# A change to a kernel

A Trainium2 kernel in raw Bass. Each change is traced through the code before it is run; then its result is given, and at the end why.

## The inputs

From the reference program:

~~~python
kernel_name = 'mk_metaformer_d2_conv_nchw1024_r4_d5f992'
~~~

The reference program's inputs, by name, type and shape:

~~~text
x: float32 [4, 256, 24, 24]
L0_conv_global_token: float32 [1, 1, 64]
L0_conv_in_proj_w: float32 [256, 64]
L0_conv_conv_w: float32 [128, 4]
L0_conv_conv_b: float32 [128]
L0_conv_x_proj_w: float32 [36, 128]
L0_conv_dt_proj_w: float32 [128, 4]
L0_conv_dt_proj_b: float32 [128]
L0_conv_A_log: float32 [128, 16]
L0_conv_D: float32 [128]
L0_conv_out_proj_w: float32 [64, 128]
L0_ffn_gate_w: float32 [8, 256]
L0_ffn_w1: float32 [8, 1024, 256]
L0_ffn_w2: float32 [8, 256, 1024]
L1_conv_global_token: float32 [1, 1, 64]
L1_conv_in_proj_w: float32 [256, 64]
L1_conv_conv_w: float32 [128, 4]
L1_conv_conv_b: float32 [128]
L1_conv_x_proj_w: float32 [36, 128]
L1_conv_dt_proj_w: float32 [128, 4]
L1_conv_dt_proj_b: float32 [128]
L1_conv_A_log: float32 [128, 16]
L1_conv_D: float32 [128]
L1_conv_out_proj_w: float32 [64, 128]
L1_ffn_gate_w: float32 [8, 256]
L1_ffn_w13_weight: float32 [8, 1024, 256]
L1_ffn_w2_weight: float32 [8, 256, 512]
~~~

## The kernel

This version passes the check below. Parts that the changes do not touch are left out, as marked.

~~~python
from contextlib import ExitStack, contextmanager
import concourse.bass as bass
from concourse import mybir
F32 = mybir.dt.float32
BF16 = mybir.dt.bfloat16
U32 = mybir.dt.uint32
ALU = mybir.AluOpType
ACT = mybir.ActivationFunctionType
AX = mybir.AxisListType.X
P = 128
BATCH, SIDE = 4, 24
PIX = SIDE * SIDE
TOK = BATCH * PIX
ROWS = 4
PT = ROWS * SIDE
T = 4 * PT
NT = TOK // PT
TPB = PIX // PT
N = 16
TAPS = 4
E = 8
Q = 4
QW = P // Q
# ... lines 24 to 27 left out
PAD = 2
IMG = PAD + 2 * PIX
EXP_LN, SILU = "natural_log_exp_and_others", "silu_and_others"
PACK = {}
# ... lines 32 to 34 left out
    PACK[_name] = (_at, _at + _w)
# ... lines 36 to 38 left out
def semaphores(nc):
    made = []
    def new(name):
        made.append(nc.alloc_semaphore(name))
        return made[-1]
    yield new
    nc.clear_and_free_semaphores(made)
    nc.all_engine_barrier()
def wait(eng, sem, count):
    if isinstance(count, int) and count <= 0:
        return
    eng.wait_ge(sem, count)
def tile_pairs(eng, body):
    body(0)
    with eng.Fori(1, NT // 2 - 1) as p:
# ... lines 54 to 161 stand in the diff
    def relu():
        nc.scalar.activation(s["r"], ps, ACT.Relu, bias=bias).then_inc(sem["relu"], 1)
    def decayed():
        act.wait_ge(sem["abs"], k + 1)
        nc.scalar.activation(s["e"], s["a"], ACT.Exp, scale=-1.0).then_inc(sem["e"], 1)
    def plus_one():
        act.wait_ge(sem["e"], k + 1)
        nc.scalar.activation(s["f"], s["e"], ACT.Identity, bias=1.0).then_inc(sem["f"], 1)
    def minus_one():
        act.wait_ge(sem["f"], k + 1)
        nc.scalar.activation(s["g"], s["f"], ACT.Identity, bias=-1.0).then_inc(sem["g"], 1)
    def log():
# ... lines 174 to 180 stand in the diff
        return wp[0:rows, a:b]
    w_z = par("in_z").rearrange("p (j d) -> p j d", j=2)
    w_out = par("out").rearrange("p (j c) -> p j c", j=2)
    w_b = par("brep").rearrange("p (k m) -> p k m", k=Q)
    FOLDS = ((0, 1, 0), (1, 1, 1), (2, 0, 0), (3, 0, 1), (4, 0, 2))
    with ExitStack() as ctx:
        new = ctx.enter_context(semaphores(nc))
        def sb(name, shape, dt=F32):
            return ctx.enter_context(nc.sbuf_tensor(f"{L}_{name}", shape, dt))
        sem = {k: new(f"{L}_{k}") for k in
               ("u_in z_in u zs bc dt_in bc_out abs relu e f g l dt dt_out w b dbu dbu_p da scan first carry hc skip y yz "
                "out res").split()}
        tsem = {k: new(f"{L}_tok_{k}") for k in ("abs", "relu", "e", "f", "g", "l", "sum", "w")}
        s_tok, s_fold, s_negA, s_zero = new(f"{L}_tok"), new(f"{L}_fold"), new(f"{L}_negA"), new(f"{L}_zero")
        s_gate = new(f"{L}_gate")
# ... lines 196 to 204 left out
        carry = sb("carry", [P, N])
        tok = sb("tok", [P, 16])
        ln_one = sb("ln_one", [P, 2])
        u = sb("u", [P, 2, T])
        zs = sb("zs", [P, 2, T])
        sp = {k: sb("sp_" + k, [P, T]) for k in "arefgl"}
# ... lines 211 to 214 left out
        h = sb("h", [P, 3, N, T + 1])
        hc = h[:, 2, :, 0:T]
# ... lines 217 to 222 stand in the diff
        def da(c):
            at = 1024 * (c // 2 % 2) + (RESET + 1 if c % 2 == 0 else 512 + 1)
# ... lines 225 to 235 left out
        def column(t, img, back):
            return Xn[:, bass.ds(t * (T // 2) + img * PAD + (PAD - back), T // 2)]
# ... lines 238 to 245 stand in the diff
                if 0 in which:
                    wait(pe, sem["w"], t)
                    wait(pe, sem["dt_out"], t)
                for k in which:
                    g, j, back = FOLDS[k]
                    mm = nc.tensor.matmul(ua_ps[:, j * (T // 2):(j + 1) * (T // 2)], fold[:, g, :],
                                          column(t, img, back), start=(k in (0, 2)), stop=(k in (1, 4)))
                if 4 in which:
                    mm.then_inc(sem["u_in"], 1)
            def z_in(t, img):
                for j in range(2):
                    mm = nc.tensor.matmul(zb_ps[:, j * (T // 2):(j + 1) * (T // 2)], w_z[:, j, :],
# ... lines 258 to 265 left out
            def add_relu(t):
                pe.wait_ge(sem["relu"], t + 1)
                nc.tensor.matmul(ua_ps, ident[:], sp["r"][:], start=True, stop=False)
            def add_log(t):
                pe.wait_ge(sem["e"], t + 1)
                nc.tensor.matmul(ua_ps, ident[:], sp["e"][:], start=False, stop=False)
                pe.wait_ge(sem["g"], t + 1)
                nc.tensor.matmul(ua_ps, minus[:], sp["g"][:], start=False, stop=False)
                pe.wait_ge(sem["l"], t + 1)
                nc.tensor.matmul(ua_ps, ident[:], sp["l"][:], start=False, stop=True).then_inc(sem["dt"], 1)
            def spread_b(t, r, k):
                wait(pe, sem["dbu"], 3 * t + k)
                nc.tensor.matmul(b_ps, w_b[:, k, :], u[:, r, :], start=True, stop=True).then_inc(sem["b"], 1)
# ... lines 279 to 282 left out
            def sum_y(t, r, k):
                pe.wait_ge(sem["hc"], Q * t + k + 1)
                for g in range(Q):
                    mm = nc.tensor.matmul(y_ps[g * QW:(g + 1) * QW, :], same[:, 0:QW], hc[:, Q * k + g, :],
                                          start=False, stop=(k == Q - 1))
                mm.then_inc(sem["y"], 1)
            def project_out(t):
                pe.wait_ge(sem["yz"], t + 1)
                x = X[:, :, bass.ds(t * PT, PT)].rearrange("p i (h w) -> p h i w", w=SIDE)
                nc.tensor.matmul(zb_ps[:, 0:T // 2].rearrange("p (h i w) -> p h i w", i=2, w=SIDE), ident[:], x,
                                 start=True, stop=False)
                for j in range(2):
# ... lines 295 to 328 stand in the diff
                spread_b(t, r, 1)
                if more == 2:
# ... lines 331 to 370 left out
        def _(act):
# ... lines 372 to 396 left out
            def steps(t):
                return softplus_heads(nc, act, sem, heads, ua_ps, par("dt_b"), t)
# ... lines 399 to 410 left out
            def carry(r, p, groups):
# ... lines 412 to 415 left out
                else:
                    q = p + 1
                    last = h[:, 2 - (q % (TPB // 2) + 1) // 2, Q * k0:Q * k1, T] if isinstance(q, int) else \
# ... lines 419 to 433 stand in the diff
            nc.scalar.preload_act_table_set(EXP_LN)
            dt_head(0)
# ... lines 436 to 456 stand in the diff
                for j in range(J):
                    if j == J - 1 and more == 2:
                        for step in steps(t + 2)[3:]:
# ... lines 460 to 490 left out
        def _(dve):
# ... lines 492 to 495 left out
                    wait(dve, sem["carry"], 2 * t - 3)
                wait(dve, sem["hc"], Q * (t - 2) + k + 1)
                if k == 2:
                    wait(dve, sem["carry"], 2 * t - 3)
# ... lines 500 to 503 left out
            def scan(t, r, j):
# ... lines 505 to 511 left out
                    wait(dve, sem["carry"], 2 * t - 1)
                if j == 2 * (Q - 1):
                    wait(dve, sem["carry"], 2 * t)
                nc.vector.tensor_tensor_scan(h_pair(r, j), da_pair(j), h_pair(r, j), 0.0, ALU.mult, ALU.add
                                             ).then_inc(sem["scan"], 1)
            def times_u(t, r, before):
                dve.wait_ge(sem["dt_out"], t + 1)
                for s, count in before:
                    wait(dve, s, count)
                nc.vector.scalar_tensor_tensor(out=dw[:, 1, :], in0=ua_ps, scalar=ln_one[:, 1:2], in1=u[:, r, :],
                                               op0=ALU.add, op1=ALU.mult).then_inc(sem["w"], 1)
            def gate(t, r):
                dve.wait_ge(sem["y"], Q * t + Q)
# ... lines 525 to 550 stand in the diff
            dve.wait_ge(sem["first"], 2)
            def tile(t, r, p, last):
# ... lines 553 to 571 left out
        def _(pool):
# ... lines 573 to 579 left out
            def times_b(t, r, p, k):
# ... lines 581 to 584 left out
                wait(pool, sem["carry"], 2 * t - 5 + k)
                g = 1 if k == 2 else 0
# ... lines 587 to 593 stand in the diff
            pool.wait_ge(s_negA, 4)
            nc.gpsimd.tensor_tensor(tok[:, 10:11], q["l"], ln_one[:, 1:2], ALU.add).then_inc(tsem["sum"], 1)
            pool.wait_ge(tsem["sum"], 2)
            nc.gpsimd.tensor_tensor(q["e"], q["a"], tok[:, 10:11], ALU.add).then_inc(tsem["sum"], 1)
            pool.wait_ge(tsem["relu"], 1)
            pool.wait_ge(tsem["sum"], 3)
            nc.gpsimd.tensor_tensor(tok[:, 8:9], q["e"], q["r"], ALU.add).then_inc(tsem["sum"], 1)
            pool.wait_ge(tsem["sum"], 4)
            nc.gpsimd.tensor_tensor(tok[:, 9:10], tok[:, 8:9], tok[:, 0:1], ALU.mult).then_inc(tsem["sum"], 1)
# ... lines 603 to 608 stand in the diff
                times_b(t, r, p, 3)
                for k in range(1, Q):
# ... lines 611 to 617 left out
        def _(sp_):
            def count(v):
                return v if isinstance(v, int) else sp_.to_reg(v)
            def send(t, r, p):
# ... lines 622 to 633 left out
                wait(sp_, sem["dbu"], by_b)
                wait(sp_, sem["dbu_p"], by_b_p)
# ... lines 636 to 638 left out
                sp_.wait_ge(s_cb_row[r], there)
                wait(sp_, sem["hc"], mixed)
                for n in range(Q):
                    sp_.dma_start(cbq[n * QW:(n + 1) * QW, r].rearrange("p k t -> p (k t)"),
                                  cb_rows[r, n].unsqueeze(0).to_broadcast([QW, QR * T])).then_inc(s_cb[r], 16)
# ... lines 644 to 650 stand in the diff
D = 256
KD = (KT + 1) // 2
class Chain:
    def __init__(self, eng, sem):
        self.eng, self.sem, self.n = eng, sem, 0
    def __call__(self, ins):
        self.n += 1
        ins.then_inc(self.sem, 1)
        self.eng.wait_ge(self.sem, self.n)
def keep_warm(nc, m, n):
    for _ in range(n):
        nc.tensor.matmul(m["ps"][:, 4, :], m["ident"][:], m["X"][:, 0, 0:512], start=True, stop=True)
BELOW = -3.0e38
WIDE = D + E
# ... lines 665 to 667 left out
def route(nc, m, L, gate, grouped, eps, loads):
    ps, iota, X, wp = m["ps"], m["iota"], m["X"], m["wp"]
    C2 = 2 * NQ
    K = TOK // TS
    with ExitStack() as ctx:
        new = ctx.enter_context(semaphores(nc))
        def sb(name, shape, dt=F32):
            return ctx.enter_context(nc.sbuf_tensor(f"{L}_{name}", shape, dt))
        sem = {k: new(f"{L}_{k}") for k in
               "made sq sum ln rstd rows expo ask_e marks rank chain parts away at_k hi lo at_pa at_p map".split()}
# ... lines 678 to 687 left out
        steps = sb("steps", [P, K])
# ... lines 689 to 700 left out
        space, big, tef = dead(WIDE), dead(2 * KD * E), dead(2 * KD)
        spread_mk = dead(C2 * E).rearrange("p (s c) -> p s c", s=2)
        eq, low = (dead(NQ * E).rearrange("p (q e) -> p q e", e=E) for _ in range(2))
        sq = dead(4 * D).rearrange("p (b d) -> p b d", d=D)
        block = ctx.enter_context(nc.Block())
# ... lines 706 to 716 left out
        def _(pe):
            for q in range(NQ):
                wait(pe, sem["rows"], q - 7)
                for i in range(2):
                    mm = nc.tensor.matmul(made(q), X[:, i, q * P:(q + 1) * P], gate[:, i, :], start=(i == 0), stop=(i == 1))
                mm.then_inc(sem["made"], 1)
            pe.wait_ge(sem["rows"], NQ)
            keep_warm(nc, m, 11 if grouped else 4)
            pe.wait_ge(sem["marks"], 1)
            nc.tensor.matmul(ps[:, 5, 0:NQ * E], m["tri"][:], ma[:].rearrange(flat), start=True, stop=False)
            nc.tensor.matmul(ps[:, 5, 0:NQ * E], m["ones"][:], tot[:].rearrange(flat), start=False, stop=True)
            nc.tensor.matmul(ps[:, 6, 0:E], m["ones"][:], tot[:, :, NQ - 1], start=True, stop=True).then_inc(sem["rank"], 1)
            keep_warm(nc, m, 9)
            pe.wait_ge(sem["lo"], 1)
            pe.wait_ge(sem["hi"], 1)
            for c in range(C2):
                if c % CG == 0 and c < CV:
                    pe.wait_ge(sem["at_p"], c // CG + 1)
                elif c % CG == 0:
                    pe.wait_ge(sem["at_pa"], (c - CV) // CG + 1)
                mm = nc.tensor.matmul(ps[:, 7, 0:2 * KT], at_p[:, c, :], who[:, c].rearrange("p a k -> p (a k)"),
                                      start=(c == 0), stop=(c == C2 - 1))
            mm.then_inc(sem["map"], 1)
# ... lines 740 to 745 left out
                nc.scalar.activation(sq[:, q % 4, :], made(q)[:, 0:D], ACT.Square).then_inc(sem["sq"], 1)
# ... lines 747 to 750 left out
                                         ).then_inc(sem["ln"], 1)
                    act.wait_ge(sem["ln"], k + 1)
                    nc.scalar.activation(ss[:, 1, q - 1:q + 1], ss[:, 1, q - 1:q + 1], ACT.Exp, scale=-0.5
                                         ).then_inc(sem["rstd"], 1)
# ... lines 755 to 759 left out
            act.wait_ge(sem["parts"], 1)
# ... lines 761 to 775 left out
                dve.wait_ge(sem["sq"], 2 * k + 2)
# ... lines 777 to 779 left out
                dve.wait_ge(sem["rstd"], k + 1)
                for q in (2 * k, 2 * k + 1):
                    nc.vector.tensor_scalar(row(q), made(q), ss[:, 1, q:q + 1], None, ALU.mult).then_inc(sem["rows"], 1)
# ... lines 783 to 787 left out
            dve.wait_ge(sem["rows"], NQ)
# ... lines 789 to 841 left out
            link(nc.vector.tensor_tensor_scan(cnt[:, 2, :], m["ones"][:, 0:E], cnt[:, 1, :], 0.0, ALU.mult, ALU.add))
# ... lines 843 to 855 left out
                                  ).then_inc(sem["parts"], 1)
            dve.wait_ge(sem["parts"], 1)
# ... lines 858 to 861 left out
            nc.vector.tensor_scalar(who[:, :, 1, :], at_k[:], m["row"][:], None, ALU.mult).then_inc(sem["lo"], 1)
# ... lines 863 to 879 left out
            link(nc.vector.scalar_tensor_tensor(out=back[:, 0, :], in0=back[:, 1, :], scalar=0.0, in1=m["spare"][:],
                                                op0=ALU.is_lt, op1=ALU.mult))
            link(nc.vector.tensor_tensor(m["give"][:], back[:, 0, :], back[:, 1, :], ALU.add))
        @block.gpsimd
        def _(pool):
            q = 0
            for n in SEND:
                pool.wait_ge(sem["rows"], q + n)
                src = many[:, q:q + n, 0:D] if q + n < NQ else space[:, 0:D].unsqueeze(1)
                nc.gpsimd.dma_start(m["tok_rows"][q * P:(q + n) * P, :].rearrange("(q p) d -> p q d", p=P), src
                                    ).then_inc(s_sent, 16)
                q += n
            pool.wait_ge(sem["at_k"], 1)
            nc.gpsimd.tensor_tensor(who[:, :, 0, :], at_k[:], iota[:, 0:C2].unsqueeze(2).to_broadcast([P, C2, KT]),
                                    ALU.mult).then_inc(sem["hi"], 1)
        @block.sync
        def _(sp):
            for dst, src, s in loads:
                sp.dma_start(dst, src).then_inc(s, 16)
            sp.wait_ge(s_sent, 16 * len(SEND))
# ... lines 900 to 930 stand in the diff
        return self.m["ps"][:, q % 4, 0:D].rearrange("p (i t) -> p i t", i=2)
    def sync(self, sp):
        for s, count in self.stored:
            sp.wait_ge(s, count)
        ys = self.m["ys"][0:2 * TOK, :].rearrange("(s q p) d -> p q s d", s=2, p=P)
        q = 0
        for k, n in enumerate(GOT):
            for c in range(2):
                sp.dma_start(self.got[:, q:q + n, c, :], ys[:, q:q + n, c, :]).then_inc(self.s_got[k], 16)
            q += n
        for dst, src, s in self.loads:
            sp.dma_start(dst, src).then_inc(s, 16)
        if self.out is not None:
            q = 0
            for n in SENT:
                self.added(sp, q + n)
                sp.dma_start(self.out[:, :, q * P:(q + n) * P], self.m["X"][:, :, q * P:(q + n) * P]
                             ).then_inc(self.s_out, 16)
                q += n
# ... lines 950 to 957 stand in the diff
                act.wait_ge(self.s_got[arrives[g]], 32)
                first = self.got[:, g, 0, :]
                nc.scalar.activation(first, first, ACT.Copy, scale=self.m["p01"][:, 0, g:g + 1]).then_inc(sem["scaled"], 1)
            b = g - LAG
# ... lines 962 to 969 stand in the diff
            if g < NQ:
                dve.wait_ge(sem["scaled"], g + 1)
                second = self.got[:, g, 1, :]
                nc.vector.scalar_tensor_tensor(out=second, in0=second, scalar=self.m["p01"][:, 1, g:g + 1],
                                               in1=self.got[:, g, 0, :], op0=ALU.mult, op1=ALU.add
                                               ).then_inc(sem["mixed"], 1)
            b = g - LAG
# ... lines 977 to 986 stand in the diff
            if g < NQ:
                pe.wait_ge(sem["mixed"], g + 1)
                if g > 3:
                    self.added(pe, g - 3)
                with_x = self.on_act(g)
                if with_x:
                    nc.tensor.matmul(self.turned_ps(g), ident[:], self.x(g), start=True, stop=False)
                for i in range(2):
# ... lines 995 to 1003 stand in the diff
    BF = 4
# ... lines 1005 to 1007 left out
    with ExitStack() as ctx:
        new = ctx.enter_context(semaphores(nc))
        def sb(name, shape, dt=F32):
            return ctx.enter_context(nc.sbuf_tensor(f"{L}_{name}", shape, dt))
        def sems(name, n=2):
            return [new(f"{L}_{name}{k}") for k in range(n)]
        s_x, s_y = sems("x"), sems("y")
        sem = {k: new(f"{L}_{k}") for k in
# ... lines 1016 to 1021 left out
        w1_t = m["Xn"][:, 0:4 * F].rearrange("p (h i f) -> p h i f", h=2, i=2)
        rows_of = {k: sb(k, [P, 2, 2], U32) for k in ("take", "give")}
        done = {k: sb(f"{k}_done", [P, 2, 2]) for k in rows_of}
# ... lines 1025 to 1031 stand in the diff
            combine.sync(sp)
        def loop(eng, body):
# ... lines 1034 to 1043 left out
        def _(pool):
            def carry_wait(name, step, r):
                nc.gpsimd.tensor_tensor(done[name][:, step, r:r + 1], m["ones"][:, 0:1], m["ones"][:, 1:2], ALU.mult)
            def index(name, k, r):
                copy, n = rows_of[name], tiles(k)
                src = m[name][:, bass.ds(2 * k, n)]
# ... lines 1050 to 1123 left out
        def _(act):
            def body(k, r):
                wait(act, sem["out"], k - 1)
                for h in range(tiles(k)):
                    for b in range(AB):
                        act.wait_ge(sem["hid"], k * NBK + h * NBH + b + 1)
                        dst = (gl if gated else hT)[:, r, h, BF * b:BF * (b + 1), :].rearrange("p b t -> p (b t)")
                        nc.scalar.activation(dst, ps[:, h * NBH + b, :], ACT.Silu if gated else ACT.Gelu
                                             ).then_inc(sem["act"], 1)
            loop(act, body)
            combine.scalar(act)
# ... lines 1135 to 1174 left out
def program(nc, inputs, out):
    with ExitStack() as ctx:
        def sb(name, shape, dt=F32):
            return ctx.enter_context(nc.sbuf_tensor(name, shape, dt))
        m = {
            "ps": ctx.enter_context(nc.psum_tensor("ps", [P, 8, 512], F32)),
            "X": sb("X", [P, 2, TOK]),
            "wp": sb("wp", [P, PACKW]),
            "Xn": sb("Xn", [P, BATCH * IMG]),
            "ident": sb("ident", [P, P]),
            "ones": sb("ones", [P, P]),
            "ones_c": sb("ones_c", [P, P]),
            "same": sb("same", [P, P + Q]),
            "tri": sb("tri", [P, P]),
            "iota": sb("iota", [P, P]),
            "row": sb("row", [P, 1]),
            "spare": sb("spare", [P, KT]),
# ... lines 1192 to 1198 left out
            "ys": nc.dram_tensor("results", (2 * TOK + KT * TS, D), F32, kind="Internal").ap(),
        }
# ... lines 1201 to 1207 stand in the diff
            @block.vector
# ... lines 1209 to 1226 stand in the diff
                    nc.sbuf_tensor(f"L{layer}_w2", [P, E, HB, D], F32) as w2:
                loaded = [new(f"L{layer}_w{k}") for k in range(2 * E)]
                loads = [(w1[:, e].rearrange("p i f -> p (i f)"), inputs[f"up{layer}"][e], loaded[2 * e]) for e in range(E)] \
# ... lines 1230 to 1237 stand in the diff
    a = np.zeros((P, PACKW), np.float32)
    def put(name, v, r0=0, c0=0):
        a[r0:r0 + v.shape[0], PACK[name][0] + c0:PACK[name][0] + c0 + v.shape[1]] = v
# ... lines 1241 to 1266 left out
    arrays["same"] = np.concatenate([np.tile(np.eye(QW), (Q, Q)), np.repeat(np.eye(Q), QW, 0)], 1).astype(np.float32)
    arrays["tri"] = np.triu(np.ones((P, P), np.float32), 1) - np.float32(1)
    arrays["iota"] = np.tile(np.arange(P, dtype=np.float32), (P, 1))
# ... lines 1270 to 1276 left out
        gate = chans_first(np.asarray(inputs[f"L{l}_ffn_gate_w"])).reshape(P, 2, E)
        centre = np.eye(D, dtype=np.float32).reshape(2, P, D).transpose(1, 0, 2) - np.float32(1 / D)
        arrays[f"gate{l}"] = np.ascontiguousarray(np.concatenate([centre, gate], 2))
        arrays[f"up{l}"] = chans_first(np.asarray(inputs[f"L{l}_ffn_{up}"])).reshape(E, P, -1)
        w2 = np.asarray(inputs[f"L{l}_ffn_{down}"])
        w2 = w2.reshape(E, 64, 2, 2, -1, P).transpose(0, 5, 4, 2, 3, 1)
# ... lines 1283 to 1297 left out
~~~

## The check

Each version is built for the chip and then run in the instruction-level simulator with its race detector on. The run must end, and the outputs must be finite and agree with the reference within bounds. A version can fail by a data race, a semaphore race, a deadlock, NaN or inf, wrong values, a read of memory that it has not written, or a refusal by the build. The simulator fills memory that was never written with NaN and refuses most reads of bytes that still belong to an earlier tile.

## Change 1, to the kernel above

~~~diff
--- before.py
+++ after.py
@@ -54,108 +54,92 @@
         body(p)
     body(NT // 2 - 1)
 class Norm:
-    def __init__(self, nc, m, L, ctx, new, eps, bank, ready, tok=None, space=None):
-        self.nc, self.m, self.eps, self.bank, self.ready, self.tok = nc, m, eps, bank, ready, tok
-        self.NB = 2 * BATCH if tok else 6
-        self.W = TOK // self.NB
-        self.IN = SIDE if tok else P
-        self.sem = {k: new(f"{L}_{k}") for k in ("mean", "cent", "sq", "var", "ln", "rstd", "norm")}
-        if space is None:
-            space = ctx.enter_context(nc.sbuf_tensor(f"{L}_space", [P, 7 * self.W], F32))[:]
-        self.sq = space[:, 0:4 * self.W].rearrange("p (b i w) -> p b i w", b=2, i=2)
-        self.rs = space[:, 4 * self.W:7 * self.W].rearrange("p (b w) -> p b w", b=3)
-        self.steps = self.NB + 2
+    NB, W = 2 * BATCH, TOK // (2 * BATCH)
+    def __init__(self, nc, m, L, new, space, eps, arrived, x_in):
+        self.nc, self.m, self.eps, self.arrived, self.x_in = nc, m, eps, arrived, x_in
+        self.sem = {k: new(f"{L}_norm_{k}") for k in ("both", "mean", "cent", "sq", "sqs", "var", "ln", "rstd", "norm")}
+        W = self.W
+        self.sq = space[:, 0:4 * W].rearrange("p (b i w) -> p b i w", b=2, i=2)
+        self.rs = space[:, 4 * W:7 * W].rearrange("p (b w) -> p b w", b=3)
+        self.sum_x = space[:, 7 * W:9 * W].rearrange("p (b w) -> p b w", b=2)
+        self.sum_sq = space[:, 9 * W:11 * W].rearrange("p (b w) -> p b w", b=2)
     def block_of(self, q):
         W = self.W
-        if self.tok:
-            a = (q // 2) * IMG + PAD + (q % 2) * 2 * W
-            return self.m["Xn"][:, a:a + 2 * W].rearrange("p (h i w) -> p i h w", i=2, w=SIDE)
-        return self.m["Xn"][:, q * 2 * W:(q + 1) * 2 * W].rearrange("p (g i t) -> p i g t", i=2, t=P)
+        a = (q // 2) * IMG + PAD + (q % 2) * 2 * W
+        return self.m["Xn"][:, a:a + 2 * W].rearrange("p (h i w) -> p i h w", i=2, w=SIDE)
+    def x(self, q):
+        return self.m["X"][:, :, q * self.W:(q + 1) * self.W]
     def rows(self, v):
-        return v.rearrange("p (h w) -> p h w", w=self.IN)
+        return v.rearrange("p (h w) -> p h w", w=SIDE)
+    def halves(self, v):
+        return v.rearrange("p i (h w) -> p i h w", w=SIDE)
     def both(self, v):
-        return self.rows(v).unsqueeze(1).to_broadcast([P, 2, self.W // self.IN, self.IN])
+        return self.rows(v).unsqueeze(1).to_broadcast([P, 2, self.W // SIDE, SIDE])
     def mean_ps(self, q):
-        return self.m["ps"][:, self.bank + q % 2, 0:self.W]
+        return self.m["ps"][:, 4 + q % 2, 0:self.W]
     def var_ps(self, q):
-        return self.m["ps"][:, self.bank + 2 + q % 2, 0:self.W]
-    def tensor(self, pe, q):
-        nc, sem, W, ones = self.nc, self.sem, self.W, self.m["ones_c"]
-        if q < self.NB:
-            wait(pe, sem["cent"], q - 1)
-            self.ready(pe, q)
-            for i in range(2):
-                mm = nc.tensor.matmul(self.mean_ps(q), ones[:], self.m["X"][:, i, q * W:(q + 1) * W],
-                                      start=(i == 0), stop=(i == 1))
-            mm.then_inc(sem["mean"], 1)
-        if 0 < q <= self.NB:
-            b = q - 1
-            pe.wait_ge(sem["sq"], 2 * b + 2)
-            wait(pe, sem["ln"], b - 1)
-            for i in range(2):
-                mm = nc.tensor.matmul(self.var_ps(b), ones[:], self.sq[:, b % 2, i, :], start=(i == 0), stop=(i == 1))
-            mm.then_inc(sem["var"], 1)
-    def vector_heads(self, dve):
-        if self.tok:
-            tok, tok_in = self.tok
-            dve.wait_ge(tok_in, 16)
-            for b in range(BATCH):
-                self.nc.vector.memset(self.m["Xn"][:, b * IMG:b * IMG + 1], 0.0)
-                self.nc.vector.tensor_copy(self.m["Xn"][:, b * IMG + 1:b * IMG + PAD], tok)
-    def vector(self, dve, q):
-        nc, sem, W = self.nc, self.sem, self.W
-        if q < self.NB:
-            self.ready(dve, q)
-            dve.wait_ge(sem["mean"], q + 1)
-            nc.vector.tensor_tensor(self.block_of(q), self.m["X"][:, :, q * W:(q + 1) * W].rearrange(
-                "p i (h w) -> p i h w", w=self.IN), self.both(self.mean_ps(q)), ALU.subtract).then_inc(sem["cent"], 1)
-        if q > 1:
-            b = q - 2
-            dve.wait_ge(sem["rstd"], b + 1)
-            nc.vector.tensor_tensor(self.block_of(b), self.block_of(b), self.both(self.rs[:, b % 3, :]), ALU.mult
-                                    ).then_inc(sem["norm"], 1)
-    def scalar(self, act, q):
+        a = 224 if q % 2 == 0 else 1
+        return self.m["ps"][:, 2 + q % 2, a:a + self.W]
+    def x_there(self, eng, q):
+        eng.wait_ge(self.x_in[q if q < 2 else q // 2 + 1], 16)
+    def sum_halves(self, pool, q):
+        self.x_there(pool, q)
+        wait(pool, self.sem["mean"], q - 1)
+        self.nc.gpsimd.tensor_tensor(self.sum_x[:, q % 2, :], self.x(q)[:, 0], self.x(q)[:, 1], ALU.add
+                                     ).then_inc(self.sem["both"], 1)
+    def mean(self, pe, q):
+        nc, sem, ones = self.nc, self.sem, self.m["ones_c"]
+        wait(pe, sem["cent"], q - 1)
+        if q == 0:
+            self.x_there(pe, q)
+            nc.tensor.matmul(self.mean_ps(q), ones[:], self.x(q)[:, 0], start=True, stop=False)
+            nc.tensor.matmul(self.mean_ps(q), ones[:], self.x(q)[:, 1], start=False, stop=True).then_inc(sem["mean"], 1)
+            return
+        pe.wait_ge(sem["both"], q)
+        nc.tensor.matmul(self.mean_ps(q), ones[:], self.sum_x[:, q % 2, :], start=True, stop=True).then_inc(sem["mean"], 1)
+    def centre(self, dve, q):
+        self.x_there(dve, q)
+        dve.wait_ge(self.sem["mean"], q + 1)
+        self.nc.vector.tensor_tensor(self.block_of(q), self.halves(self.x(q)), self.both(self.mean_ps(q)), ALU.subtract
+                                     ).then_inc(self.sem["cent"], 1)
+    def square(self, dve, q):
+        dve.wait_ge(self.sem["cent"], q + 1)
+        if q == 2:
+            dve.wait_ge(self.sem["var"], 1)
+        wait(dve, self.sem["sqs"], q - 2)
+        self.nc.vector.tensor_tensor(self.halves(self.sq[:, q % 2]), self.block_of(q), self.block_of(q), ALU.mult
+                                     ).then_inc(self.sem["sq"], 1)
+    def sum_squares(self, pool, q):
+        pool.wait_ge(self.sem["sq"], q + 1)
+        if q > 2:
+            pool.wait_ge(self.sem["var"], q - 1)
+        self.nc.gpsimd.tensor_tensor(self.sum_sq[:, q % 2, :], self.sq[:, q % 2, 0, :], self.sq[:, q % 2, 1, :], ALU.add
+                                     ).then_inc(self.sem["sqs"], 1)
+    def variance(self, pe, q):
+        nc, sem, ones = self.nc, self.sem, self.m["ones_c"]
+        wait(pe, sem["ln"], q - 1)
+        if q == 0:
+            pe.wait_ge(sem["sq"], 1)
+            nc.tensor.matmul(self.var_ps(q), ones[:], self.sq[:, 0, 0, :], start=True, stop=False)
+            nc.tensor.matmul(self.var_ps(q), ones[:], self.sq[:, 0, 1, :], start=False, stop=True).then_inc(sem["var"], 1)
+            return
+        pe.wait_ge(sem["sqs"], q)
+        nc.tensor.matmul(self.var_ps(q), ones[:], self.sum_sq[:, q % 2, :], start=True, stop=True).then_inc(sem["var"], 1)
+    def deviation(self, act, q):
         nc, sem, rs = self.nc, self.sem, self.rs
-        if q < self.NB:
-            act.wait_ge(sem["cent"], q + 1)
-            wait(act, sem["var"], q - 1)
-            for i in range(2):
-                nc.scalar.activation(self.rows(self.sq[:, q % 2, i, :]), self.block_of(q)[:, i], ACT.Square
-                                     ).then_inc(sem["sq"], 1)
-        if 0 < q <= self.NB:
-            b = q - 1
-            act.wait_ge(sem["var"], b + 1)
-            wait(act, sem["norm"], b - 2)
-            nc.scalar.activation(rs[:, b % 3, :], self.var_ps(b), ACT.Ln, bias=self.eps).then_inc(sem["ln"], 1)
-            act.wait_ge(sem["ln"], b + 1)
-            nc.scalar.activation(rs[:, b % 3, :], rs[:, b % 3, :], ACT.Exp, scale=-0.5).then_inc(sem["rstd"], 1)
-def layer_norm(nc, m, L, eps, tok=None, loads=(), x_in=None, settled=()):
-    def ready(eng, q):
-        if x_in and q % 2 == 0:
-            eng.wait_ge(x_in[q // 2], 16)
-    with ExitStack() as ctx:
-        norm = Norm(nc, m, L, ctx, ctx.enter_context(semaphores(nc)), eps, 0, ready, tok)
-        block = ctx.enter_context(nc.Block())
-        @block.sync
-        def _(sp):
-            for dst, src, s in loads:
-                sp.dma_start(dst, src).then_inc(s, 16)
-            for s in settled:
-                sp.wait_ge(s, 16)
-        @block.tensor
-        def _(pe):
-            for q in range(norm.steps):
-                norm.tensor(pe, q)
-        @block.vector
-        def _(dve):
-            norm.vector_heads(dve)
-            for q in range(norm.steps):
-                norm.vector(dve, q)
-        @block.scalar
-        def _(act):
-            nc.scalar.preload_act_table_set(EXP_LN)
-            for q in range(norm.steps):
-                norm.scalar(act, q)
+        act.wait_ge(sem["var"], q + 1)
+        wait(act, sem["norm"], q - 2)
+        nc.scalar.activation(rs[:, q % 3, :], self.var_ps(q), ACT.Ln, bias=self.eps).then_inc(sem["ln"], 1)
+        act.wait_ge(sem["ln"], q + 1)
+        nc.scalar.activation(rs[:, q % 3, :], rs[:, q % 3, :], ACT.Exp, scale=-0.5).then_inc(sem["rstd"], 1)
+    def heads(self, tok):
+        for b in range(BATCH):
+            self.nc.vector.memset(self.m["Xn"][:, b * IMG:b * IMG + 1], 0.0)
+            self.nc.vector.tensor_copy(self.m["Xn"][:, b * IMG + 1:b * IMG + PAD], tok)
+    def scale(self, dve, q):
+        dve.wait_ge(self.sem["rstd"], q + 1)
+        self.nc.vector.tensor_tensor(self.block_of(q), self.block_of(q), self.both(self.rs[:, q % 3, :]), ALU.mult
+                                     ).then_inc(self.sem["norm"], 1)
 def softplus_heads(nc, act, sem, s, ps, bias, k):
     def absolute():
         nc.scalar.activation(s["a"], ps, ACT.Abs, bias=bias).then_inc(sem["abs"], 1)
@@ -174,7 +158,7 @@
         act.wait_ge(sem["f"], k + 1)
         nc.scalar.activation(s["l"], s["f"], ACT.Ln).then_inc(sem["l"], 1)
     return absolute, relu, decayed, plus_one, minus_one, log
-def mamba(nc, m, L, wp, router):
+def mamba(nc, m, L, wp, router, eps, arrived, x_in, loads, settled):
     X, Xn, ps, ident, same = m["X"], m["Xn"], m["ps"], m["ident"], m["same"]
     def par(name, rows=P):
         a, b = PACK[name]
@@ -217,6 +201,7 @@
         of_token = h[:, 2, :, T]
         yz = sb("yz", [P, T])
         cb_rows, dw_rows = m["cb_rows"], m["dw_rows"]
+        norm = Norm(nc, m, L, new, sb("space", [P, 11 * Norm.W])[:], eps, arrived, x_in)
         def bank(k, w=T):
             return ps[:, k, 0:w]
         flat = ps[:].rearrange("p b t -> p (b t)")
@@ -238,8 +223,9 @@
         def spread(v):
             return v.unsqueeze(1).to_broadcast([P, Q, T])
         block = ctx.enter_context(nc.Block())
-        tok_ps = ps[:, 2, 256:257]
-        gate_ps = ps[:, 3, 256:256 + E]
+        tok_ps = ps[:, 1, 400:401]
+        gate_ps = ps[:, 1, 420:420 + E]
+        first_b, first_w = ps[:, 5, 400:400 + Q], ps[:, 5, 400 + Q:400 + 2 * Q]
         @block.tensor
         def _(pe):
             def u_in(t, img, which):
@@ -295,34 +281,56 @@
                     mm = nc.tensor.matmul(zb_ps[:, 0:T // 2], w_out[:, j, :], js(yz[:])[:, j, :],
                                           start=False, stop=(j == 1))
                 mm.then_inc(sem["out"], 1)
-            for i in range(2):
-                mm = nc.tensor.matmul(gate_ps, m["ones_c"][:], router[:, i, D:WIDE], start=(i == 0), stop=(i == 1))
-            mm.then_inc(s_gate, 1)
+            norm.mean(pe, 0)
+            pe.wait_ge(arrived["pack"], 16)
             nc.tensor.matmul(bank(0, P), par("xdt", 4), par("dtw", 4), start=True, stop=True).then_inc(s_tok, 1)
-            pe.wait_ge(s_fold, 3)
+            norm.mean(pe, 1)
+            norm.variance(pe, 0)
+            norm.mean(pe, 2)
+            pe.wait_ge(s_fold, 1)
             nc.tensor.matmul(bank(1, 1), fold[:, 0, :], par("tok"), start=True, stop=True).then_inc(s_tok, 1)
+            pe.wait_ge(norm.sem["norm"], 1)
             u_in(0, 0, range(5))
             z_in(0, 0)
+            norm.variance(pe, 1)
             pe.wait_ge(s_tok, 4)
             project_dt(0, 0)
             pe.wait_ge(sem["zs"], 1)
             project_bc(0, 0)
+            norm.mean(pe, 3)
+            norm.variance(pe, 2)
+            pe.wait_ge(arrived["ident"], 16)
+            add_relu(0)
+            pe.wait_ge(s_fold, 3)
+            add_log(0)
             pe.wait_ge(s_zero, 4)
             nc.tensor.matmul(tok_ps, w_dt[:], tok[:, 0:1], start=True, stop=True).then_inc(s_tok, 1)
-            for k in range(Q):
-                nc.tensor.matmul(ps[:, 5, k:k + 1], w_b[:, k, :], tok[:, 0:1], start=True, stop=True)
-            add_relu(0)
-            add_log(0)
             u_in(1, 0, range(5))
+            norm.mean(pe, 4)
+            norm.variance(pe, 3)
+            norm.mean(pe, 5)
             project_dt(1, 1)
             pe.wait_ge(sem["bc_out"], 1)
             project_bc(1, 1)
-            spread_b(0, 0, 0)
+            norm.variance(pe, 4)
+            pe.wait_ge(arrived["gate"], 16)
+            for i in range(2):
+                mm = nc.tensor.matmul(gate_ps, m["ones_c"][:], router[:, i, D:WIDE], start=(i == 0), stop=(i == 1))
+            mm.then_inc(s_gate, 1)
+            for k in range(Q):
+                nc.tensor.matmul(first_b[:, k:k + 1], w_b[:, k, :], tok[:, 0:1], start=True, stop=True)
+            norm.mean(pe, 6)
+            norm.variance(pe, 5)
+            pe.wait_ge(arrived["same"], 16)
             pe.wait_ge(tsem["w"], 1)
-            mm = nc.tensor.matmul(ps[:, 5, Q:2 * Q], same[:, 0:P], tok[:, 12:16], start=True, stop=True)
-            mm.then_inc(s_tok, 1)
+            nc.tensor.matmul(first_w, same[:, 0:P], tok[:, 12:16], start=True, stop=True).then_inc(s_tok, 1)
             add_relu(1)
             add_log(1)
+            norm.mean(pe, 7)
+            norm.variance(pe, 6)
+            norm.variance(pe, 7)
+            pe.wait_ge(norm.sem["cent"], Norm.NB)
+            spread_b(0, 0, 0)
             pe.wait_ge(s_tok, 7)
             def tile(t, r, img1, img2, more):
                 first = isinstance(t, int) and t == 0
@@ -419,15 +427,17 @@
                         h[:, bass.ds(2 - (q % (TPB // 2) + 1) // 2, 1), Q * k0:Q * k1, T].rearrange("p o c -> p (o c)")
                 nc.scalar.copy(h[:, 1 - r, Q * k0:Q * k1, 0], last).then_inc(sem["carry"], 1)
             nc.scalar.preload_act_table_set(EXP_LN)
+            nc.scalar.activation(ln_one[:, 0:1], m["ones"][:, 0:1], ACT.Ln).then_inc(s_negA, 1)
+            act.wait_ge(arrived["pack"], 16)
             nc.scalar.activation(negA[:, 1, :], par("A"), ACT.Exp).then_inc(s_negA, 1)
-            act.wait_ge(s_negA, 1)
+            act.wait_ge(s_negA, 2)
             nc.scalar.mul(negA[:, 0, :], negA[:, 1, :], -1.0).then_inc(s_negA, 1)
-            nc.scalar.activation(ln_one[:, 0:1], m["ones"][:, 0:1], ACT.Ln).then_inc(s_negA, 1)
-            act.wait_ge(s_negA, 3)
             nc.scalar.mul(ln_one[:, 1:2], ln_one[:, 0:1], -1.0).then_inc(s_negA, 1)
-            act.wait_ge(s_tok, 2)
+            act.wait_ge(s_tok, 1)
             nc.scalar.copy(w_dt[:], bank(0, P)).then_inc(s_tok, 1)
+            norm.deviation(act, 0)
             nc.scalar.preload_act_table_set(SILU)
+            act.wait_ge(s_tok, 3)
             nc.scalar.activation(tok[:, 0:1], bank(1, 1), ACT.Silu, bias=par("conv_b")).then_inc(s_tok, 1)
             silu_u(0, 0)
             silu_z(0, 0)
@@ -436,21 +446,25 @@
             for step in steps(0)[2:]:
                 step()
             take_bc(0, ())
-            act.wait_ge(s_tok, 5)
-            of_tok = softplus_heads(nc, act, tsem, {k: tok[:, 2 + q:3 + q] for q, k in enumerate("arefgl")},
-                                    tok_ps, par("dt_b"), 0)
+            norm.deviation(act, 1)
             act.wait_ge(s_negA, 4)
             take_dt(0, ())
-            for step in of_tok:
+            act.wait_ge(s_tok, 5)
+            for step in softplus_heads(nc, act, tsem, {k: tok[:, 2 + q:3 + q] for q, k in enumerate("arefgl")},
+                                       tok_ps, par("dt_b"), 0):
                 step()
+            norm.deviation(act, 2)
             nc.scalar.preload_act_table_set(SILU)
             silu_u(1, 1)
             nc.scalar.preload_act_table_set(EXP_LN)
+            norm.deviation(act, 3)
             dt_head(1)
+            norm.deviation(act, 4)
             for step in steps(1)[2:]:
                 step()
+            for q in range(5, Norm.NB):
+                norm.deviation(act, q)
             take_bc(1, [(s_cb_row[0], 16)])
-            act.wait_ge(s_negA, 4)
             act.wait_ge(s_zero, 4)
             def tile(t, r, p, more):
                 first = isinstance(t, int) and t == 0
@@ -525,26 +539,53 @@
                 dve.wait_ge(sem["zs"], t + 1)
                 wait(dve, sem["out"], t)
                 nc.vector.tensor_tensor(yz[:], zs[:, r, :], y_ps, ALU.mult).then_inc(sem["yz"], 1)
+            norm.centre(dve, 0)
+            norm.square(dve, 0)
+            dve.wait_ge(arrived["pack"], 16)
             nc.vector.tensor_tensor(fold[:].rearrange("p g d -> p (g d)"), par("in_u"), par("taps"), ALU.mult
                                     ).then_inc(s_fold, 1)
+            norm.heads(par("tok"))
+            norm.centre(dve, 1)
+            norm.scale(dve, 0)
+            norm.square(dve, 1)
+            dve.wait_ge(arrived["ident"], 16)
             nc.vector.tensor_scalar(diagD[:], ident[:], par("D"), None, ALU.mult).then_inc(s_fold, 1)
             nc.vector.tensor_scalar(minus[:], ident[:], -1.0, None, ALU.mult).then_inc(s_fold, 1)
-            dve.wait_ge(s_gate, 1)
-            nc.vector.tensor_tensor(router[:, :, D:WIDE], router[:, :, D:WIDE],
-                                    gate_ps.unsqueeze(1).to_broadcast([P, 2, E]), ALU.subtract)
+            norm.centre(dve, 2)
+            norm.square(dve, 2)
             dve.wait_ge(s_tok, 4)
             for j in range(2):
                 nc.vector.memset(da_pair(j)[:, 0:1], 0.0).then_inc(s_zero, 1)
                 nc.vector.memset(da_pair(j)[:, T + 1:T + 2], 0.0).then_inc(s_zero, 1)
+            norm.centre(dve, 3)
+            norm.square(dve, 3)
             times_u(0, 0, ())
+            norm.scale(dve, 1)
+            norm.scale(dve, 2)
+            norm.centre(dve, 4)
+            norm.square(dve, 4)
+            norm.centre(dve, 5)
+            norm.square(dve, 5)
+            norm.scale(dve, 3)
+            norm.centre(dve, 6)
+            norm.square(dve, 6)
+            norm.centre(dve, 7)
+            norm.square(dve, 7)
+            norm.scale(dve, 4)
+            norm.scale(dve, 5)
+            dve.wait_ge(s_gate, 1)
+            nc.vector.tensor_tensor(router[:, :, D:WIDE], router[:, :, D:WIDE],
+                                    gate_ps.unsqueeze(1).to_broadcast([P, 2, E]), ALU.subtract)
             dve.wait_ge(s_tok, 6)
             nc.vector.tensor_tensor(carry[:].rearrange("p (k g) -> p k g", k=Q),
                                     m["ones"][:, 0:N].rearrange("p (k g) -> p k g", k=Q),
-                                    ps[:, 5, 0:Q].unsqueeze(2).to_broadcast([P, Q, Q]), ALU.mult).then_inc(sem["first"], 1)
+                                    first_b.unsqueeze(2).to_broadcast([P, Q, Q]), ALU.mult).then_inc(sem["first"], 1)
             dve.wait_ge(sem["first"], 1)
             nc.vector.tensor_tensor(of_token.rearrange("p (k g) -> p k g", k=Q),
                                     carry[:].rearrange("p (k g) -> p k g", k=Q),
-                                    ps[:, 5, Q:2 * Q].unsqueeze(1).to_broadcast([P, Q, Q]), ALU.mult).then_inc(s_tok, 1)
+                                    first_w.unsqueeze(1).to_broadcast([P, Q, Q]), ALU.mult).then_inc(s_tok, 1)
+            norm.scale(dve, 6)
+            norm.scale(dve, 7)
             dve.wait_ge(s_tok, 7)
             nc.vector.tensor_copy(h[:, 0, :, 0], of_token).then_inc(sem["first"], 1)
             times_b(0, 0, 0, 0)
@@ -587,7 +628,18 @@
                 nc.gpsimd.tensor_tensor(driven(r, k)[:, g:Q], dwq[:, r, g:Q, 1, :],
                                         cbq[:, r, Q + 3 - k, :].unsqueeze(1).to_broadcast([P, Q - g, T]), ALU.mult
                                         ).then_inc(sem["dbu_p"], 1)
+            for b in (1, 2, 3):
+                norm.sum_halves(pool, b)
+            norm.sum_squares(pool, 1)
+            norm.sum_halves(pool, 4)
+            norm.sum_squares(pool, 2)
+            norm.sum_squares(pool, 3)
+            norm.sum_halves(pool, 5)
+            norm.sum_squares(pool, 4)
+            norm.sum_halves(pool, 6)
+            norm.sum_squares(pool, 5)
             q = {k: tok[:, 2 + i:3 + i] for i, k in enumerate("arefgl")}
+            pool.wait_ge(arrived["same"], 16)
             pool.wait_ge(tsem["g"], 1)
             nc.gpsimd.tensor_tensor(q["a"], q["e"], q["g"], ALU.subtract).then_inc(tsem["sum"], 1)
             pool.wait_ge(tsem["l"], 1)
@@ -603,6 +655,9 @@
             pool.wait_ge(tsem["sum"], 5)
             nc.gpsimd.tensor_tensor(tok[:, 12:16], tok[:, 9:10].to_broadcast([P, Q]), same[:, P:P + Q], ALU.mult
                                     ).then_inc(tsem["w"], 1)
+            norm.sum_halves(pool, 7)
+            norm.sum_squares(pool, 6)
+            norm.sum_squares(pool, 7)
             def tile(t, r, p, last):
                 times_b(t, r, p, 2)
                 times_c(t, r, p, 0)
@@ -644,7 +699,11 @@
             def pair(p):
                 send(2 * p, 0, p)
                 send(2 * p + 1, 1, p)
+            for dst, src, s in loads:
+                sp_.dma_start(dst, src).then_inc(s, 16)
             tile_pairs(sp_, pair)
+            for s in settled:
+                sp_.wait_ge(s, 16)
 TS = 128
 KT = (2 * TOK + E * (TS - 1)) // TS
 NQ = TOK // P
@@ -900,31 +959,20 @@
 GOT = (1, 1) + (2,) * ((NQ - 2) // 2)
 SENT = (6, 6, 4, 2)
 LAG = 2
-LATE_P, LATE_D, LATE_A = LAG - 1, LAG, LAG + 1
 class Combine:
-    def __init__(self, nc, m, L, ctx, new, space, stored, out=None, then=None):
+    def __init__(self, nc, m, L, ctx, new, space, stored, out=None, loads=()):
         self.nc, self.m, self.out, self.stored = nc, m, out, stored
         self.got = space[:, 0:2 * NQ * D].rearrange("p (q s d) -> p q s d", s=2, d=D)
         self.s_got = [new(f"{L}_got{k}") for k in range(len(GOT))]
         self.s_out = new(f"{L}_sent")
         self.sem = {k: new(f"{L}_{k}") for k in "scaled mixed turned added_d added_a".split()}
-        self.norm, self.loads = None, ()
-        if then:
-            eps, tok, self.loads = then
-            self.norm = Norm(nc, m, f"{L}n", ctx, new, eps, 4, lambda eng, q: self.added(eng, self.groups(q)), tok,
-                             space[:, 2 * NQ * D:2 * NQ * D + 7 * (TOK // (2 * BATCH))])
-        self.every = 3 if then else 2
+        self.loads = loads
     def on_act(self, q):
-        return q % self.every == self.every - 1
-    def groups(self, q):
-        return -(-(q + 1) * self.norm.W // P)
+        return q % 2 == 1
     def added(self, eng, n):
         by_act = sum(self.on_act(q) for q in range(n))
         wait(eng, self.sem["added_d"], n - by_act)
         wait(eng, self.sem["added_a"], by_act)
-    def after(self, g, late):
-        steps = range(self.norm.steps) if self.norm else ()
-        return [q for q in steps if min(self.groups(q) + late, NQ + LAG - 1) == g]
     def x(self, q):
         return self.m["X"][:, :, q * P:(q + 1) * P]
     def turned_ps(self, q):
@@ -950,8 +998,6 @@
             sp.wait_ge(self.s_out, 16 * len(SENT))
     def scalar(self, act):
         nc, sem = self.nc, self.sem
-        if self.norm:
-            nc.scalar.preload_act_table_set(EXP_LN)
         arrives = [k for k, n in enumerate(GOT) for _ in range(n)]
         for g in range(NQ + LAG):
             if g < NQ:
@@ -962,8 +1008,6 @@
             if b >= 0 and self.on_act(b):
                 act.wait_ge(sem["turned"], b + 1)
                 nc.scalar.copy(self.x(b), self.turned_ps(b)).then_inc(sem["added_a"], 1)
-            for n in self.after(g, LATE_A):
-                self.norm.scalar(act, n)
     def vector(self, dve):
         nc, sem = self.nc, self.sem
         for g in range(NQ + LAG):
@@ -977,10 +1021,6 @@
             if b >= 0 and not self.on_act(b):
                 dve.wait_ge(sem["turned"], b + 1)
                 nc.vector.tensor_tensor(self.x(b), self.x(b), self.turned_ps(b), ALU.add).then_inc(sem["added_d"], 1)
-            for n in self.after(g, LATE_D):
-                self.norm.vector(dve, n)
-        if self.norm:
-            self.norm.vector_heads(dve)
     def tensor(self, pe):
         nc, sem, ident = self.nc, self.sem, self.m["ident"]
         for g in range(NQ + LAG):
@@ -995,9 +1035,7 @@
                     mm = nc.tensor.matmul(self.turned_ps(g)[:, i], self.got[:, g, 1, i * P:(i + 1) * P], ident[:],
                                           start=not with_x, stop=not with_x or i == 1)
                 mm.then_inc(sem["turned"], 1)
-            for n in self.after(g, LATE_P):
-                self.norm.tensor(pe, n)
-def experts(nc, m, L, w1, w2, loaded, F, gated, out=None, then=None):
+def experts(nc, m, L, w1, w2, loaded, F, gated, out=None, after=()):
     ps, ident = m["ps"], m["ident"]
     FB = F // P
     HB = FB // 2 if gated else FB
@@ -1025,7 +1063,7 @@
         def tiles(k):
             return KT % 2 if isinstance(k, int) and k == KD - 1 and KT % 2 else 2
         stored = [(s_y[r], 16 * sum(tiles(k) for k in range(r, KD, 2))) for r in range(2)]
-        combine = Combine(nc, m, f"{L}s", ctx, new, w1[:].rearrange("p e i f -> p (e i f)"), stored, out, then)
+        combine = Combine(nc, m, f"{L}s", ctx, new, w1[:].rearrange("p e i f -> p (e i f)"), stored, out, after)
         block = ctx.enter_context(nc.Block())
         @block.sync
         def _(sp):
@@ -1201,7 +1239,7 @@
         gates = sb("gates", [P, 2, 2, WIDE])
         s_const = {k: ctx.enter_context(nc.semaphore(f"const_{k}")) for k in
                    "ident same tri iota gate0 gate1 row spare".split()}
-        s_x = [ctx.enter_context(nc.semaphore(f"x{k}")) for k in range(BATCH)]
+        s_x = [ctx.enter_context(nc.semaphore(f"x{k}")) for k in range(BATCH + 1)]
         s_pack = [ctx.enter_context(nc.semaphore(f"pack{k}")) for k in range(2)]
         s_one = ctx.enter_context(nc.semaphore("one"))
         with nc.Block() as block:
@@ -1209,18 +1247,17 @@
             def _(eng):
                 nc.vector.memset(m["ones"][:], 1.0).then_inc(s_one, 1)
                 nc.vector.memset(m["ones_c"][:], 1.0 / 256).then_inc(s_one, 1)
-        a, b = PACK["tok"]
         wp = m["wp"]
-        by_image = [(m["X"][:, :, k * PIX:(k + 1) * PIX], inputs["x"][:, :, k * PIX:(k + 1) * PIX], s_x[k])
-                    for k in range(BATCH)]
-        rest = [(m["ident"][:], "ident"), (m["same"][:], "same"), (m["tri"][:], "tri"),
-                (m["iota"][:], "iota"), (gates[:, 0], "gate0"), (gates[:, 1], "gate1"),
-                (m["row"][:], "row"), (m["spare"][:], "spare")]
-        loads = by_image[0:1] + [(wp[:], inputs["pack0"], s_pack[0])] + by_image[1:] \
-            + [(dst, inputs[k], s_const[k]) for dst, k in rest]
-        layer_norm(nc, m, "L0c", 1e-6, (wp[:, a:b], s_pack[0]), loads, s_x, [s_const[k] for _, k in rest])
+        ends = (0, PIX // 2) + tuple(PIX * (k + 1) for k in range(BATCH))
+        parts = [(m["X"][:, :, a:b], inputs["x"][:, :, a:b], s) for a, b, s in zip(ends, ends[1:], s_x)]
+        rest = [(m["ident"][:], "ident"), (gates[:, 0], "gate0"), (m["same"][:], "same"), (m["tri"][:], "tri"),
+                (m["iota"][:], "iota"), (gates[:, 1], "gate1"), (m["row"][:], "row"), (m["spare"][:], "spare")]
+        consts = [(dst, inputs[k], s_const[k]) for dst, k in rest]
+        first_loads = parts[0:1] + [(wp[:], inputs["pack0"], s_pack[0])] + parts[1:3] + consts[0:3] + parts[3:] + consts[3:]
         for layer, gated in enumerate((False, True)):
-            mamba(nc, m, f"L{layer}", wp, gates[:, layer])
+            arrived = {"pack": s_pack[layer], "gate": s_const[f"gate{layer}"], "ident": s_const["ident"], "same": s_const["same"]}
+            mamba(nc, m, f"L{layer}", wp, gates[:, layer], 1e-6, arrived, s_x, () if layer else first_loads,
+                  () if layer else [s_const[k] for _, k in rest])
             F = 1024
             HB = F // P // (2 if gated else 1)
             with semaphores(nc) as new, nc.sbuf_tensor(f"L{layer}_w1", [P, E, 2, F], F32) as w1, \
@@ -1230,8 +1267,7 @@
                     + [(w2[:, e].rearrange("p b d -> p (b d)"), inputs[f"down{layer}"][e], loaded[2 * e + 1]) for e in range(E)]
                 route(nc, m, f"L{layer}r", gates[:, layer], gated, 1e-5, loads)
                 if layer == 0:
-                    then = (1e-6, (wp[:, a:b], s_pack[1]), [(wp[:], inputs["pack1"], s_pack[1])])
-                    experts(nc, m, "L0e", w1, w2, loaded, F, gated, then=then)
+                    experts(nc, m, "L0e", w1, w2, loaded, F, gated, after=[(wp[:], inputs["pack1"], s_pack[1])])
                 else:
                     experts(nc, m, "L1e", w1, w2, loaded, F, gated, out=out)
 def pack(np, g):
~~~

### Trace

1. The hunks in diff order.
 - `Norm`: rewritten. NB=8, W=288. Means go in banks 4/5 cols 0:288; variances in bank 2 cols 224:512 and bank 3 cols 1:289. New buffers are `sum_x` and `sum_sq`; new semaphores are `both` and `sqs`. `layer_norm` is removed.
 - `mamba` signature: takes eps, arrivals, loads and settled; `space` is [P, 3168] fp32.
 - PSUM names: `tok_ps` and `gate_ps` move to bank 1 cols 400 and 420; `first_b`/`first_w` to bank 5 cols 400:408.
 - PE, ACT, DVE and Pool prologues: norm steps are interleaved, and the `s_tok`, `s_negA`, `s_fold` and `s_gate` steps are reordered.
 - Sync: issues the loads and waits on `settled` last.
 - `Combine`/`experts`: the fused norm is removed and `on_act` is `q % 2 == 1`.
 - `program`: five `s_x`, a new load order and the `arrived` dictionaries.

2. X arrivals. `ends` is 0, 288, 576, 1152, 1728, 2304, giving five parts. `x_there` maps q=0,1 to parts 0,1; q=2,3 to 2; q=4,5 to 3; q=6,7 to 4. These match the columns 288q. In layer 1 the counts are already 16 and X was finished in an earlier block.

3. Are the norm double buffers reused too early? `sum_halves(q)` waits `mean` ≥ q-1, so mean(q-2) has read the slot. `mean(q)` waits `cent` ≥ q-1. `square(3)` waits `sqs` ≥ 1, so sum_squares(1) has read sq[1]; `square(2)` waits `var` ≥ 1, because variance(0) reads sq[0] directly. `sum_squares(3)` waits `var` ≥ 2, and `variance(q)` waits `ln` ≥ q-1. At q=7, `deviation` waits `norm` ≥ 5, which is scale(4), the former user of rs[1]. All of these close.

4. Does Xn reach its readers? `u_in(0, 0, range(5))` waits `norm` ≥ 1. The heads precede scale(0) on DVE, whose queue is strict FIFO. Block 0 covers 576 columns, three tiles of 192. PE enters the loop after `pe.wait_ge(s_tok, 7)`, whose DVE increment follows scale(5), so tiles through 17 are ready. Blocks 6 and 7 are scaled before the DVE work of the tile loop.

5. Is there a cycle? PE mean(3) needs `cent` ≥ 2; DVE centre(3) then needs mean 4. PE variance(2) needs squares from DVE square(2), ahead of the memsets. `u_in(1)` needs `w` 1 from `times_u(0)`, which waits on ACT `take_dt(0)`, after `deviation(1)`, which needs `var` 2; PE issued that earlier. PE mean(6) needs `cent` 5, variance(5) needs square(5), and variance(7) needs `ln` 6 from `deviation(5)`. ACT `deviation(7)` needs scale(4), placed after square(7), and square(7) needs `sqs` 5. Pool reaches `sum_halves(7)` after the token `w`, which needs ACT's token steps. No cycle appears in the printed lines.

6. ACT tables and constants. `deviation(0)` runs under EXP_LN, then SILU; EXP_LN is loaded again before `dt_head(0)`, and before `deviation(3)`. `s_negA` now counts ln_one, negA exp, negA mul, ln_one mul; the wait for 2 covers both inputs of the two multiplies, and later waits ask for 4. All increments come from ACT.

7. `s_tok` by increment. PE's `xdt` matmul makes it 1. ACT then runs `act.wait_ge(s_tok, 1)` and `nc.scalar.copy(w_dt[:], bank(0, P)).then_inc(s_tok, 1)`. PE meanwhile runs mean(1), variance(0), mean(2), `pe.wait_ge(s_fold, 1)` and the `bank(1, 1)` matmul with `.then_inc(s_tok, 1)`. Does anything order these two increments?
 - `mean(1)` waits on Pool; `variance(0)` on `sq`, with `ln` ≥ -1 skipped; `mean(2)` on `cent` ≥ 1 and Pool; `s_fold` is DVE's. None depends on the ACT copy, and the copy depends on none of them.
 - The removed `act.wait_ge(s_tok, 2)` had placed both PE increments before the ACT one, so every value had one author.
 - Now the step 1→2 can be ACT's or PE's, and so can 2→3. `act.wait_ge(s_tok, 3)` is met by whichever comes last.

8. Is that harmless? Three increments are required and the fourth comes only after this wait, so the data behind the wait is complete either way, and the later 4, 5, 6 and 7 are ordered. By values nothing goes wrong. By the semaphore rule, though, two unordered engines increment one semaphore and either can meet the wait for 3. Elsewhere the kernel gives each engine its own semaphore: `dbu`/`dbu_p`, `added_d`/`added_a`, and `hi`/`lo` waited as two ones where one count of 2 would have served.

9. Bank sharing. DVE's memsets of `da_pair(1)` lie in banks 2 and 3, at columns the variance slices avoid. They follow `s_tok` 4. PE variance(1) (bank 3) is not ordered with them, nor is variance(2) (bank 2), nor ACT `deviation(1)`. PE's `first_b` matmuls in bank 5 follow variance(4), whose `sqs` 4 needs only square(4), so DVE centre(5) may still be reading bank 5. The bytes are disjoint. The Trainium skill's PSUM page states that two engines on one bank and quadrant collide whatever the columns. If the detector works by bank, these fail too, later than step 7.

10. Remaining hunks. `gate_ps` and `tok_ps` share bank 1 at separate columns. `spread_b(0,0,0)` follows `cent` ≥ 8. `Combine` with alternate groups is the form layer 1 already used. Pool operands are all SBUF. `space` adds 12,672 bytes; the SBUF total rests on lines left out.

11. Weighing. The norm's dataflow and liveness close. The earliest fault is the unordered pair of `s_tok` increments before ACT's wait for 3, present on every schedule as a missing order. Bank overlaps come after it. The forecast is a semaphore race; a detector that accepts complete counts and disjoint bytes would pass it.

Verdict before the run: it fails with a semaphore race (chance of passing: 40 in 100).

### Result

The version failed with a data race.

~~~text
PsumBankConflict: PSUM bank conflict (core 0): DVE WRITE(ps) and the earlier PE WRITE(ps) both use PSUM bank 3, partitions 0-31, and nothing orders them: the earlier instruction is PE instruction #16 and engine DVE is only synchronized with PE instructions through #8.
Prior Instruction I-93 :  PE Matmult wait:S[L0_norm_sqs]>=1 out=[dt.float32@ps_set+1537:[[4096, 128], [1, 288]]] in=[dt.float32@L0_space_set+2880:[[3168, 128], [1, 288]], dt.float32@ones_c_set:[[128, 128], [1, 128]]] start_tensor_calc=True stop_tensor_calc=True tile_size=(128, 128) tile_position=(0, 0)  update:S[L0_norm_var]++1
Current Instruction I-1152 : DVE Memset out=[dt.float32@ps_set+1536:[[4096, 128], [1, 1]]] mode=Const constant=0  update:S[L0_zero]++1
~~~

## Trying a fix

Step 9 names this fault. PE #16 is `variance(1)`, writing bank 3 from column 1 (`ps_set+1537`); DVE's memset of column 0 (`ps_set+1536`) follows only `s_tok` 4, which covers PE through #8. Step 9's `first_b` overlap and the late `gate_ps` read also need order.

~~~diff
--- before.py
+++ after.py
@@ -318,8 +318,8 @@
                 mm = nc.tensor.matmul(gate_ps, m["ones_c"][:], router[:, i, D:WIDE], start=(i == 0), stop=(i == 1))
             mm.then_inc(s_gate, 1)
+            norm.mean(pe, 6)
+            norm.variance(pe, 5)
             for k in range(Q):
                 nc.tensor.matmul(first_b[:, k:k + 1], w_b[:, k, :], tok[:, 0:1], start=True, stop=True)
-            norm.mean(pe, 6)
-            norm.variance(pe, 5)
             pe.wait_ge(arrived["same"], 16)
             pe.wait_ge(tsem["w"], 1)
@@ -540,4 +540,6 @@
                 wait(dve, sem["out"], t)
                 nc.vector.tensor_tensor(yz[:], zs[:, r, :], y_ps, ALU.mult).then_inc(sem["yz"], 1)
+            nc.vector.memset(da_pair(1)[:, 0:1], 0.0).then_inc(s_zero, 1)
+            nc.vector.memset(da_pair(1)[:, T + 1:T + 2], 0.0).then_inc(s_zero, 1)
             norm.centre(dve, 0)
             norm.square(dve, 0)
@@ -555,7 +557,6 @@
             norm.square(dve, 2)
             dve.wait_ge(s_tok, 4)
-            for j in range(2):
-                nc.vector.memset(da_pair(j)[:, 0:1], 0.0).then_inc(s_zero, 1)
-                nc.vector.memset(da_pair(j)[:, T + 1:T + 2], 0.0).then_inc(s_zero, 1)
+            nc.vector.memset(da_pair(0)[:, 0:1], 0.0).then_inc(s_zero, 1)
+            nc.vector.memset(da_pair(0)[:, T + 1:T + 2], 0.0).then_inc(s_zero, 1)
             norm.centre(dve, 3)
             norm.square(dve, 3)
@@ -572,9 +573,9 @@
             norm.centre(dve, 7)
             norm.square(dve, 7)
-            norm.scale(dve, 4)
-            norm.scale(dve, 5)
             dve.wait_ge(s_gate, 1)
             nc.vector.tensor_tensor(router[:, :, D:WIDE], router[:, :, D:WIDE],
                                     gate_ps.unsqueeze(1).to_broadcast([P, 2, E]), ALU.subtract)
+            norm.scale(dve, 4)
+            norm.scale(dve, 5)
             dve.wait_ge(s_tok, 6)
             nc.vector.tensor_tensor(carry[:].rearrange("p (k g) -> p k g", k=Q),
~~~

The `da_pair(1)` memsets now precede `square(0)`, hence every variance; `s_zero` still totals four. `variance(5)` orders `first_b` after `centre(5)`. The gate subtraction precedes `scale(4)`, for which `deviation(7)` waits, so ACT's later bank 1 writes follow it. PE issues the gate matmuls before `mean(6)`, so the moved wait closes no cycle. Bank assignments and tile waits in left-out lines remain the main risk; another unordered bank pair could still show. Chance of passing: 75 in 100.

The patched version passed the check.

The run confirms that the patched version passes the check; it was not run on a chip. The patch cures the fault: the early memsets precede all variance matmuls. It gives up the earlier place of the `first_b` matmuls, and the gate wait now precedes `scale(4)`. Those two hunks were not tested alone. That the late `gate_ps` read "also need[s] order" guesses at left-out ACT tile lines, as does the forecast's "ACT's later bank 1 writes".

## Why change 1 failed

The rule comes from the Trainium skill's PSUM page: two engines may not use one bank and 32-partition quadrant unordered, whatever the columns. Before the change `layer_norm` and the fused norm of `experts` ended in blocks of their own, so no variance matmul was in flight beside these memsets.

A chip would be harmed if the accesses overlap: the page reports `PSUM_COLLISION` and mostly dropped VectorE writes.

The trace in hindsight. Step 9 found the pair, "PE variance(1) (bank 3) is not ordered with them", then made it depend on "If the detector works by bank". The page that it cites ignores columns, so the pair was a fault by the chip's rule and belonged in the forecast; the run reported it as a data race.

Steps 8 and 11 took the `s_tok` increments for the earlier fault. Step 8 had already shown that the wait for 3 needs all three increments, and the fourth is ACT's own, after that wait. An increment ordered after a wait does not race with it; calling this a fault rested on the kernel's habit elsewhere. The patched version keeps those lines and passed.

Step 9's second overlap is supported by the printed waits: `first_b` in bank 5 against `norm.centre(dve, 5)`, though waits inside `project_dt` and `project_bc` are left out and no run shows it. The patched version orders the pair by `variance(5)`.

Step 10 cleared `gate_ps` and `tok_ps` by "separate columns", the wrong ground. Better ground is that variance(4)'s wait for `ln` 3 follows ACT's token steps.

To carry over. When work is interleaved into a block whose PSUM banks already have other users, list for each bank and quadrant every pair of engines and find the wait that orders it; disjoint columns settle nothing.
